# A change to a kernel

A Trainium2 kernel in raw Bass. Each change is traced through the code before it is run; then its result is given, and at the end why.

## The kernel

This version passes the check below. Parts that the changes do not touch are left out, as marked.

~~~python
import numpy as np
import concourse.bass as bass
from concourse import mybir
from contextlib import ExitStack
F32 = mybir.dt.float32
F32R = mybir.dt.float32r
ALU = mybir.AluOpType
ACT = mybir.ActivationFunctionType
AX = mybir.AxisListType
SEQ = 512
D = 256
NP = 16
# ... lines 13 to 17 left out
        self.last = None
    def wait(self, *tokens):
        for tok in tokens:
            if tok is None:
                continue
            sem, val = tok
            if self.passed.get(sem.name, 0) < val:
                self.passed[sem.name] = val
                self.ops.append(lambda e, s=sem, v=val: e.wait_ge(s, v))
    def do(self, fn, sem=None, wait=(), by=1):
        self.wait(*wait)
        if sem is None:
            self.ops.append(fn)
            return None
        self.counts[sem.name] = self.counts.get(sem.name, 0) + by
        self.ops.append(lambda e: fn(e).then_inc(sem, by))
        self.last = (sem, self.counts[sem.name])
        return self.last
# ... lines 36 to 41 left out
        self.lines = [Line({}) for _ in range(5)]
        for line in self.lines:
# ... lines 44 to 46 left out
    def sem(self, fresh=False):
        if self.spare and not fresh:
            return self.spare.pop(0)
        self.taken += 1
        return self.nc.alloc_semaphore(name=f"s{self.taken}")
    def sb(self, ctx, prefix):
        return lambda name, shape, dt=F32, side="left": ctx.enter_context(
            self.nc.sbuf_tensor(prefix + name, shape, dt, side=side))
    def all(self):
        return [line.last for line in self.lines[1:]]
# ... lines 57 to 60 left out
def phase1(core, NB, x_d, wqkv_d, wout_d, rel_d, id_d, wg_d, bg_d, al_d, xh_d, xl_d, s0_d, idx_d, cw_d, hooks):
    NG = NB * NP
    nc = core.nc
    sems = []
    def sem(name, **kw):
        sems.append(core.sem(**kw))
        return sems[-1]
    with ExitStack() as ctx:
        sb = core.sb(ctx, "a_")
        Wh = sb("Wh", [128, 2, 4096], F32R)
        Wl = sb("Wl", [128, 2, 4096], F32R)
        Oh_w = sb("Woh", [128, NP, D], F32R)
        Ol_w = sb("Wol", [128, NP, D], F32R)
        Xh = sb("Xh", [128, 2, 2, SEQ], F32R)
        Xl = sb("Xl", [128, 2, 2, SEQ], F32R)
        P = sb("P", [128, 10, SEQ])
        PT = sb("PT", [128, 10, SEQ])
# ... lines 78 to 85 left out
        X = sb("X", [128, 4, D])
        SO = sb("SO", [128, 4, D])
        ID = sb("ID", [128, 128])
# ... lines 89 to 94 left out
        HF = sb("HF", [128, 4])
# ... lines 96 to 100 left out
        ps = [ctx.enter_context(nc.psum_tensor(f"a_ps{i}", [128, 512], F32)) for i in range(8)]
# ... lines 102 to 104 left out
        s_x = [sem(f"x{i}") for i in range(2)]
# ... lines 106 to 117 left out
        s_pv, s_oh, s_ol = sem("pv"), sem("oh"), sem("ol")
        s_xm, s_g, s_ga, s_gi, s_gs = sem("xm"), sem("g"), sem("ga"), [sem(f"gi{i}") for i in range(3)], sem("gs")
        s_g2 = sem("g2")
        s_f, s_so = sem("f"), [sem("so0"), sem("so1")]
        SP, PE, DVE, AC, PO = core.lines
        T = {}
# ... lines 124 to 144 left out
        stage = [SO[:, 0:2, :], SO[:, 2:4, :]] + [PT[:, i, :].rearrange("p (a b) -> p a b", a=2) for i in range(4)]
# ... lines 146 to 164 left out
            T["wl", ch] = DVE.do(lambda e: e.tensor_tensor(lo, stage[sl], hi.bitcast(F32), ALU.subtract),
                                 s_wl, [T["w", n], T["wh", ch]])
# ... lines 167 to 183 left out
            T["rs", b] = PO.do(lambda e: e.tensor_tensor(RS[:, :], RS[:, :], HF[:, :], ALU.pow), s_rs,
                               [r, T["half"]])
        def norm_apply(b):
            for i in range(4):
                T["xn", b, i] = DVE.do(lambda e, i=i: e.tensor_scalar(
                    X[:, i, :], X[:, i, :], MV[:, i, 0:1], RS[:, i:i + 1], ALU.subtract, ALU.mult), s_xn,
                    [T["rs", b]])
# ... lines 191 to 225 left out
        def three(out, stat, mov, kts, sem_, waits, first=True, last=True):
# ... lines 227 to 298 left out
        UNITS = [[(0, 3, 0)], [(0, 2, 0), (0, 0, 384)], [(0, 1, 0), (1, 1, 256)], [(1, 3, 0)], [(1, 2, 0), (1, 0, 384)]]
        TUNITS = [[(0, 0)], [(0, 1), (0, 3)], [(0, 2), (1, 2)], [(1, 0)], [(1, 1), (1, 3)]]
# ... lines 301 to 483 left out
        for kt in range(2):
            x_transpose(0, kt)
            x_evac_hi(0, kt)
        for kt in range(2):
# ... lines 488 to 513 left out
        late = []
# ... lines 515 to 590 left out
        return T, sems
def phase2(core, NB, xh_d, xl_d, idx_d, cw_d, al_d, w1m_d, b1m_d, w2m_d, b2m_d, w1e_d, b1e_d, w2e_d, b2e_d, x_d, s0_d,
           x1_d, xn_d, rs_d):
    NT = NB * 24
    LEAD = 2
    nc = core.nc
    sems = []
    def sem(name, **kw):
        sems.append(core.sem(**kw))
# ... lines 600 to 617 stand in the diff
        B1 = sb("B1", [128, 5, 8], side="right")
        B2 = sb("B2", [128, 5, D])
# ... lines 620 to 629 left out
        R2 = sb("R2", [128, NB, 4])
        HF = sb("HF", [128, 4], side="right")
        CW = sb("CW", [128, NB, 2], side="right")
# ... lines 633 to 639 stand in the diff
        s_x = [sem(f"x{i}") for i in range(2)]
        s_b1 = [sem(f"b1{i}") for i in range(5)]
        s_b2 = [sem(f"b2{i}") for i in range(5)]
        s_cw, s_al, s_ix, s_xn = sem("cw"), sem("al"), sem("ix"), sem("xn")
# ... lines 644 to 646 left out
        s_o2, s_th, s_x1, s_bn, s_rs, s_sq, s_r2, s_hf, s_o3 = (sem(n) for n in (
            "o2", "th", "res", "bn", "rs", "sq", "r2", "hf", "o3"))
        s_wh, s_wl, s_a, s_bb = sem("wh"), sem("wl"), sem("a"), sem("bb")
        s_m1, s_ge, s_hh, s_hl, s_m2, s_yo = sem("m1"), sem("ge"), sem("hh"), sem("hl"), sem("m2"), sem("yo")
        SP, PE, DVE, AC, PO = core.lines
# ... lines 652 to 659 stand in the diff
        def expert(e, b, k):
            if (b, k) not in picked:
# ... lines 662 to 689 left out
        def load_w2(w, c=0):
# ... lines 691 to 696 left out
            t = SP.do(lambda e: e.dma_start(
                S2[:, :, :], w2e_d[bass.ds(expert(e, b, k - 1), 1), :, :].rearrange(
                    "a (t p) n -> p (a t) n", p=128)), s_w[1], [T.get(("stage2",)), T["ix"]], by=16)
            for c in range(4):
                T["w", w, 4 + c] = t
        def bufs(w):
# ... lines 703 to 709 stand in the diff
            if c < 4:
                cols = slice(256 * c, 256 * c + 256)
                (h, l), st = bufs(w)[0], S1[:, :, cols]
                h, l = h[:, :, cols], l[:, :, cols]
                T["wh", w, c] = PO.do(lambda e: e.tensor_scalar(h, st, 1.0, 1.0, ALU.mult, ALU.mult), s_wh,
                                      [T["w", w, c], last1])
                T["wl", w, c] = DVE.do(lambda e: e.tensor_tensor(l, st, h.bitcast(F32), ALU.subtract), s_wl,
                                       [T["wh", w, c], last1])
            else:
                rows = slice(2 * (c - 4), 2 * (c - 4) + 2)
                (h, l), st = bufs(w)[1], S2[:, rows, :]
                h, l = h[:, rows, :], l[:, rows, :]
                f = AL[:, 1:2] if k == 0 else CW[:, b, k - 1:k]
                ft = T["a"] if k == 0 else T["cw"]
                T["wh", w, c] = PO.do(lambda e: e.tensor_scalar(h, st, f, 1.0, ALU.mult, ALU.mult), s_wh,
                                      [T["w", w, c], ft, last2])
                T["wl", w, c] = DVE.do(lambda e: e.scalar_tensor_tensor(
                    out=l, in0=st, scalar=f, in1=h.bitcast(F32), op0=ALU.mult, op1=ALU.subtract), s_wl,
                    [T["wh", w, c], last2])
            if c == 3:
                T["stage1",] = T["wl", w, c]
            if c == 7:
                T["stage2",] = T["wl", w, c]
        def mm1(n):
# ... lines 734 to 737 left out
            js = slice(128 * j, 128 * j + 128)
# ... lines 739 to 747 stand in the diff
            T["m1", n] = tok
# ... lines 749 to 761 left out
        def mm2(n):
# ... lines 763 to 766 left out
            waits = [T["hh", n], T["hl", n], T["wh", v, 4 + j // 2], T["wl", v, 4 + j // 2]]
            if n % 24 == 0:
                waits.append(T.get(("yo", b - 2)))
# ... lines 770 to 793 left out
                T["yo", b] = T["yo", b, part.start] = DVE.do(lambda e, i=i, src_=src_: e.tensor_tensor(
                    YO[:, b % 2, i, :], src_, BB[:, b % 2, :], ALU.add), s_yo,
                    [T["m2", 24 * b + 23], T["bb", b], T.get(("y", b - 2)), T.get(("xn", b - 2))])
# ... lines 797 to 833 left out
            T["rs", p] = PO.do(lambda e: e.tensor_tensor(RS[:, part], RS[:, part], HF[:, part], ALU.pow), s_rs,
                               [r, T["hf"]])
# ... lines 836 to 838 left out
                T["xn", b] = T["xn", b, p] = DVE.do(lambda e, i=i: e.tensor_scalar(
                    XN[:, i, :], YO[:, b % 2, i, :], MV[:, i, 0:1], RS[:, i:i + 1], ALU.subtract, ALU.mult), s_xn,
                    [T["rs", p], T.get(("o2", b - 1)), T.get(("sq", b - 1))])
# ... lines 842 to 851 left out
            T["r2", b] = PO.do(lambda e: e.tensor_tensor(R2[:, b, :], R2[:, b, :], HF[:, :], ALU.pow), s_r2,
                               [T["r2a", b]])
# ... lines 854 to 856 left out
        def loads(T1):
# ... lines 858 to 862 left out
            SP.wait(T1["q", NP * NB - 1], T1["k", NP * NB - 2], T1["v", 4 * NB - 1, 3])
            load_w1(0)
            T["cw"] = SP.do(lambda e: e.dma_start(CW[:, :, :].rearrange("p b k -> p (b k)"),
# ... lines 866 to 872 stand in the diff
            T["b2", 0] = SP.do(lambda e: e.dma_start(B2[:, 4, :], b2m_d.partition_broadcast(128)), s_b2[4], by=16)
            for n in range(-LEAD, NT):
                if 0 <= n + LEAD < NT:
# ... lines 876 to 884 left out
                if n == 0:
                    PE.wait(*done)
# ... lines 887 to 908 left out
                if n % 24 == 16:
# ... lines 910 to 924 stand in the diff
def place(gr):
    per = [n * SEQ + 128 for _, n in GROUPS]
    tiles = [n * SEQ * 2 // 128 + 3 for _, n in GROUPS]
    return per[gr], 4 * sum(per[:gr]), tiles[gr], sum(tiles[:gr])
ROUTED = sum(4 * place(g)[0] for g in range(len(GROUPS)))
TILES = sum(place(g)[2] for g in range(len(GROUPS)))
PLAN = dict(
# ... lines 932 to 940 left out
    e1=[(45, (0,)), (58, (1,)), (71, (2,)), (84, (3,))],
    e2=[(86, (0, False)), (87, (1, False)), (98, (0, True)), (99, (1, True))],
    wo=[(90, (0,)), (91, (1,))],
    gate=[(102, ())], route=[(108, ())])
# ... lines 945 to 948 left out
SB, SC = tuple(range(10)), tuple(range(10))
# ... lines 950 to 956 stand in the diff
    nc = core.nc
    sems = []
    def sem(name, **kw):
        sems.append(core.sem(**kw))
# ... lines 961 to 1016 stand in the diff
        OI = sb("OI", [128, 4])
        EI = sb("EI", [1, 4], mybir.dt.uint32)
        CT = sb("CT", [1, 2, 4])
        PQ = sb("PQ", [128, 4, 4])
        SEL = sb("SEL", [128, 4, 2, 4])
# ... lines 1022 to 1036 stand in the diff
        ctx.close()
        s_ld = [sem(f"ld{i}") for i in range(20)]
        (s_c, s_w, s_tab) = (sem(n) for n in ("c", "w", "tab"))
        s_xa, s_xd, s_xe = sem("xa"), sem("xd"), sem("xe")
        s_xt, s_xh, s_xl = sem("xt"), sem("xh"), sem("xl")
        s_qkv, s_t12, s_ro, s_hi, s_lo, s_v = (sem(n) for n in ("qkv", "t12", "ro", "hi", "lo", "v"))
        s_a3, s_qt, s_kt = sem("a3"), sem("qt"), sem("kt")
        s_s, s_mx, s_m4, s_m4l, s_mt, s_ms, s_mr = (sem(n) for n in ("s", "mx", "m4", "m4l", "mt", "ms", "mr"))
        s_st, s_ex, s_mk, s_pv, s_os = (sem(n) for n in ("st", "ex", "mk", "pv", "os"))
        s_e1, s_rc, s_at = (sem(n) for n in ("e1", "rc", "at"))
        s_e2, s_e2h, s_e2l, s_wo, s_x2, s_sq, s_r2, s_xr = (sem(n) for n in (
            "e2", "e2h", "e2l", "wo", "x2", "sq", "r2", "xr"))
        s_xf, s_gl, s_g, s_ga, s_ps, s_sc, s_z = sem("xf"), sem("gl"), sem("g"), sem("ga"), sem("ps"), sem("sc", fresh=True), sem("z")
        s_dv, s_v2, s_ds, s_ar, s_av, s_rh, s_rl, s_dr, s_s1 = (sem(n) for n in (
            "dv", "v2", "ds", "ar", "av", "rh", "rl", "dr", "s1"))
        s_o1, s_o2, s_o3, s_o4 = (sem(n) for n in ("o1", "o2", "o3", "o4"))
# ... lines 1053 to 1136 stand in the diff
        def a1(b, kt):
            m = bank()
# ... lines 1139 to 1142 left out
            def after():
                hi, lo = XTh[:, kt, 1:SEQ + 1], XTl[:, kt, 1:SEQ + 1]
                old = [G(("ds", b - 1)), G(("dv", b - 1)), G(("qkv", b - 1))]
                T["xh", b, kt] = AC.do(lambda e: e.activation(hi, pX[m][:, :], ACT.Copy), s_xh, [tok, T["z0"]] + old)
                T["xl", b, kt] = DVE.do(lambda e: e.tensor_tensor(lo, pX[m][:, :], hi.bitcast(F32), ALU.subtract),
# ... lines 1148 to 1154 stand in the diff
        def three(out, stat, mov, kts, sem_, waits, start=True, stop=True):
            n = 0
# ... lines 1157 to 1169 left out
        def a2(b, i):
# ... lines 1171 to 1174 left out
            def after():
                qk = pX[m][:, 0:320].rearrange("p (h d) -> p h d", d=16)
# ... lines 1177 to 1183 stand in the diff
                    t = DVE.do(lambda e, o=o: e.scalar_tensor_tensor(
                        out=T2[:, :, 8 * o:8 * o + 8], in0=qk[:, :, 8 - 8 * o:16 - 8 * o], scalar=r, in1=sn[o],
                        op0=ALU.mult, op1=ALU.mult), s_t12, w)
                T["v", b, i] = AC.do(lambda e: e.activation(
                    VP[:, b % 3, i, :, 0:16], pX[m][:, 320:384].rearrange("p (h d) -> p h d", d=16), ACT.Copy,
                    scale=r), s_v, [t, T["vone"], G(("pv", 4 * (b - 3) + 3))])
                free[m] = [t, T["v", b, i]]
                T["ro", b, i] = PO.do(lambda e: e.tensor_tensor(RO[:, :, :], T1[:, :, :], T2[:, :, :], ALU.add), s_ro,
                                      [t, G(("lo", b, i - 1), G(("lo", b - 1, 3)))])
# ... lines 1193 to 1231 left out
                T["kt", H, x, 1] = DVE.do(lambda e: e.tensor_copy(KT[64:128, H % 3, 1 - x, 1, :], pX[m][64:128, :]),
                                          s_kt, w)
# ... lines 1234 to 1241 left out
        UNITS = group(3, 2, 1, 0)
        TUNITS = group(0, 1, 2, 3)
# ... lines 1244 to 1297 left out
        def c_scores(g, u):
            n, H = 10 * g + u, g // 2
            waits = [T["mr", H], G(("ex", n - NC)), T["mkt"], T["idb"]] + ktoks(H)
# ... lines 1301 to 1310 left out
            T["stn", n] = tok
            if u == 9:
                T["st", g] = tok
# ... lines 1314 to 1320 stand in the diff
            b, j = divmod(g, 4)
            for k in ks:
                for q in range(4):
                    u, c = pt_at[q // 2, q % 2, k]
                    n = 10 * g + u
                    last = k == 3 and q == 3
# ... lines 1327 to 1348 left out
                T["at", b, j] = T["atl"] = DVE.do(lambda e: e.tensor_tensor(
                    dst, src[:, :, :, 0:16], RC[:, :, :].unsqueeze(3).to_broadcast([128, 4, 4, 16]), ALU.mult), s_at,
                    [rc, G(("e2y", b - 1))])
# ... lines 1352 to 1388 left out
                T["x2", b, half] = DVE.do(lambda e: e.tensor_tensor(x, pX[m][:, :], x, ALU.add), s_x2,
                                          [tok, T["xe", b]])
# ... lines 1391 to 1432 left out
                    (lambda e: e.tensor_tensor(C2[:, :, :, :], C2[:, :, :, :], tri, ALU.mult), [T["tri"]]),
# ... lines 1434 to 1436 left out
                    (lambda e: e.tensor_scalar(MK[:, :, :], RK[:, :, :], 2.0, None, ALU.is_lt), [G(("pos", b - 1))],
                     lambda t: T.__setitem__(("mk", b), t)),
# ... lines 1439 to 1479 left out
                    (lambda e: e.tensor_tensor(PQ[:, :, :], pos, off, ALU.add), [tok, T["off"]]),
# ... lines 1481 to 1491 left out
                        (lambda e: e.tensor_copy(EI[:, :], OFF[0:1, :]), [G("zd")], lambda t: zeros(gr, t)),
# ... lines 1493 to 1511 left out
        def zeros(gr, t):
            for k in range(4):
                def go(e, k=k):
                    v = e.value_load(EI[0:1, k:k + 1], min_val=0, max_val=ROUTED - 128)
# ... lines 1516 to 1527 stand in the diff
                tok = three(pX[m][:, 256 * i:256 * i + 256], xcols(b, 2 * half + i),
                            lambda kt: (Wwh[:, kt, :], Wwl[:, kt, :]), (0, 1), s_dv, xtoks(b) + T["ww"] + free[m],
# ... lines 1530 to 1537 left out
        def d_scores(b, p, u):
            n = (b * 2 + p) * 5 + u
            m = bank()
            wait = xtoks(b) + free[m]
            for q, (h, k, c) in enumerate(LUNITS[u]):
# ... lines 1543 to 1546 left out
                tok = three(pX[m][:, c:c + w], lambda kt: (XTh[r, p, s], XTl[r, p, s]),
                            lambda kt: (XTh[r, p, t], XTl[r, p, t]), (0,),
                            s_ds, wait, start=q == 0)
                wait = [tok] if u == 2 else ()
            if p == 1 and u == 4:
                T["ds", b] = tok
            def after():
                for h, k, c in LUNITS[u]:
# ... lines 1555 to 1561 stand in the diff
            for k in ks:
                for h in range(2):
                    u, c = l_at[h, k]
                    hh = 2 * p + h
                    last = k == 3 and h == 1
# ... lines 1567 to 1592 left out
                T["s1", b, half] = DVE.do(lambda e: e.tensor_tensor(x, pX[m][:, :], x, ALU.add), s_s1,
                                          [tok, T["xd", b]])
# ... lines 1595 to 1600 left out
        at = [(o, fn, a) for fn, lst in PLAN.items() for o, a in lst]
# ... lines 1602 to 1607 left out
        slots = {}
        for slot, _, fn, a in sorted(want):
# ... lines 1610 to 1615 left out
        for b in range(NB):
# ... lines 1617 to 1619 left out
            on(NS * b + E_LOAD, e_load, b)
            for p, (o, o2) in enumerate(AV):
# ... lines 1622 to 1630 stand in the diff
            C = 0 <= gc < 4 * NB and uc in SC
            for step in ORDER:
# ... lines 1633 to 1640 left out
                if step == "H":
                    for f in todo:
                        nxt = f()
                        if nxt:
                            waiting.append(nxt)
                if step == "V":
                    if 0 <= gc < 4 * NB:
# ... lines 1648 to 1650 left out
                        if 3 in ks:
                            waiting.append(lambda gc=gc: c_out(gc))
                    for fn, a in more.get(s, []):
                        fn(*a)
                        if fn is d_av and a[2][-1] == 3:
                            waiting.append(lambda a=a: (d_hi(a[0], a[1]), lambda: d_lo(a[0], a[1]))[1])
# ... lines 1657 to 1667 stand in the diff
    sems = []
    def sem(name, **kw):
        sems.append(core.sem(**kw))
        return sems[-1]
    with ExitStack() as ctx:
        sb = core.sb(ctx, "d_")
# ... lines 1674 to 1677 left out
        NSG, NXS, NYS = 4, 3, 2
        SG = sb("SG", [128, NSG, 2, D])
        XS = sb("XS", [128, NXS, D])
        Xh = sb("Xh", [128, 2, 2, 128], F32R)
        Xl = sb("Xl", [128, 2, 2, 128], F32R)
        S = sb("S", [128, 2, 768])
        H = sb("H", [128, 2, 768])
# ... lines 1685 to 1687 left out
        Y = sb("Y", [128, 4, 2, D])
# ... lines 1689 to 1691 left out
        ID = sb("ID", [128, 128])
# ... lines 1693 to 1705 left out
        ps = [ctx.enter_context(nc.psum_tensor(f"d_ps{i}", [128, 512], F32)) for i in range(8)]
        NM = 4
# ... lines 1708 to 1714 left out
        s_c = [sem(f"c{i}") for i in range(8)]
        s_sg = [sem(f"sg{i}", fresh=i >= 9) for i in range(9 + NSG)]
        s_xs = [sem(f"xs{i}") for i in range(NXS)]
# ... lines 1718 to 1723 left out
        SP, PE, DVE, AC, PO = core.lines
# ... lines 1725 to 1728 left out
        def ld(i, dst, src):
            return SP.do(lambda e: e.dma_start(dst, src), s_c[i], by=16)
# ... lines 1731 to 1735 left out
        PER = 9
# ... lines 1737 to 1989 left out
        def finish(u, part=slice(0, 2)):
            A, R, X = (res(u, n)[:, part, :] for n in range(3))
            t = T["o1", u] = DVE.do(lambda e: e.tensor_tensor(A, A, R, ALU.mult), s_o, [T["g", u], T["res", 1, u]])
            T["o2", u] = DVE.do(lambda e: e.tensor_tensor(A, A, X, ALU.add), s_o, [t, T["res", 2, u]])
            rows = slice(256 * u + 128 * part.start, 256 * u + 128 * part.stop)
            T["out", u] = SP.do(lambda e: e.dma_start(out_d[rows, :].rearrange("(t p) d -> p t d", p=128), A),
                                s_out[u % 2], [T["o2", u]], by=16)
# ... lines 1997 to 2008 left out
        for n in range(PER):
            split_w(done)
            done += 1
            if n == 2:
                PE.wait(T["pki", 0])
# ... lines 2014 to 2050 left out
        for u in range(N0, NU):
# ... lines 2052 to 2054 left out
            combine(u)
            for part in (slice(0, 1), slice(1, 2)) if u + 1 == NU else (slice(0, 2),):
# ... lines 2057 to 2062 stand in the diff
    NB = 8
    xh, xl = scratch("t_xh", [NB, 128, 2, SEQ]), scratch("t_xl", [NB, 128, 2, SEQ])
    s0, idx, cw = scratch("t_s0", [NB * SEQ, D]), scratch("t_idx", [NB, 8], mybir.dt.uint32), scratch("t_cw", [NB, 2])
    x1, xn, rs = scratch("t_x1", [NB * SEQ, D]), scratch("t_xn", [NB * SEQ, D]), scratch("t_rs", [128, NB, 4])
    s1, x2 = scratch("t_s1", [NB * SEQ, D]), scratch("t_x2", [NB * SEQ, D])
# ... lines 2068 to 2071 left out
    core = Core(nc)
    start2, split2, rest2 = phase2(core, NB, xh, xl, idx, cw, A["alpha"], A["W1m"], A["b1m"], A["W2m"], A["b2m"],
                                   A["W1e"], A["b1e"], A["W2e"], A["b2e"], A["x"], s0, x1, xn, rs)
    hooks = {(-1, 2): [start2]}
    for n, c in enumerate((0, 4, 1, 5, 2, 6, 3, 7)):
# ... lines 2077 to 2087 stand in the diff
def consts():
    c = np.arange(SEQ)[None, :] - 384 - np.arange(128)[:, None]
    rel = np.where(c <= 0, c, -1e30).astype(np.float32)
    msk = np.where(c <= 0, 0.0, -1e30).astype(np.float32)
    mkt = np.where(np.arange(128)[None, :] >= np.arange(128)[:, None], 0.0, -1e30).astype(np.float32)
# ... lines 2093 to 2131 left out
~~~

## The check

Each version is built for the chip and then run in the instruction-level simulator with its race detector on. The run must end, and the outputs must be finite and agree with the reference within bounds. A version can fail by a data race, a semaphore race, a deadlock, NaN or inf, wrong values, a read of memory that it has not written, or a refusal by the build. The simulator fills memory that was never written with NaN and refuses most reads of bytes that still belong to an earlier tile. The race detector takes semaphore waits and drains, with what follows from them, as order. Queue order serves between TensorE's matmuls and transposes, except in the row-tile case below; on another engine it does not order a compute instruction's write after an earlier compute instruction's read, whatever the distance. It also counts as data races, when nothing orders them, two engines on one PSUM bank and 32-partition quadrant, reads included; two matmuls from different row tiles of one tiling mode into one bank and quadrant; and two Pool instructions in which different Q7 cores both read or both write the same 16 partitions, the cores being counted from each operand's start partition. A wait on an engine's compute instruction covers its earlier compute instructions. Most reads of SBUF or PSUM bytes last written under another tensor's name are refused, padding included.

## Change 1, to the kernel above

~~~diff
--- before.py
+++ after.py
@@ -600,18 +600,15 @@
         return sems[-1]
     with ExitStack() as ctx:
         sb = core.sb(ctx, "b_")
-        Xh = sb("Xh", [128, 2, 2, SEQ], F32R)
-        Xl = sb("Xl", [128, 2, 2, SEQ], F32R)
+        X = sb("X", [128, 2, 2, 2, SEQ], F32R)
         M1h = sb("M1h", [128, 2, 1024], F32R)
         M1l = sb("M1l", [128, 2, 1024], F32R)
         S1 = sb("S1", [128, 2, 1024])
         S2 = sb("S2", [128, 8, D])
         M2h = sb("M2h", [128, 8, D], F32R)
         M2l = sb("M2l", [128, 8, D], F32R)
-        E1h = sb("E1h", [128, 2, 2, 1024], F32R)
-        E1l = sb("E1l", [128, 2, 2, 1024], F32R)
-        E2h = sb("E2h", [128, 2, 8, D], F32R)
-        E2l = sb("E2l", [128, 2, 8, D], F32R)
+        E = [[sb(f"E1h{i}", [128, 2, 1024], F32R), sb(f"E1l{i}", [128, 2, 1024], F32R),
+              sb(f"E2h{i}", [128, 8, D], F32R), sb(f"E2l{i}", [128, 8, D], F32R)] for i in range(2)]
         H = sb("H", [128, 3, SEQ])
         HH = sb("HH", [128, 3, SEQ], F32R)
         HL = sb("HL", [128, 3, SEQ], F32R)
@@ -633,7 +630,7 @@
         AL = sb("AL", [128, 2], side="right")
         IX = sb("IX", [1, NB * 8], mybir.dt.uint32, side="right")
         ps = [ctx.enter_context(nc.psum_tensor(f"b_ps{i}", [128, 512], F32)) for i in range(7)]
-        pH, pY = ps[0:3], [ps[3:5], ps[5:7]]
+        pH, pY = ps[0:3], [ps[5:7], ps[3:5]]
         ctx.close()
         s_w = [sem(f"w{i}") for i in range(2)]
         s_w0 = [sem(f"w0{i}") for i in range(8)]
@@ -652,8 +649,8 @@
         T = {}
         def load_x(b):
             w = [T.get(("m1", (b - 2) * 24 + 23)), *spilled[b:b + 1]]
-            SP.do(lambda e: e.dma_start(Xh[:, b % 2, :, :].bitcast(F32), xh_d[b]), s_x[b % 2], w, by=16)
-            T["x", b] = SP.do(lambda e: e.dma_start(Xl[:, b % 2, :, :].bitcast(F32), xl_d[b]), s_x[b % 2], by=16)
+            SP.do(lambda e: e.dma_start(X[:, b % 2, 0, :, :].bitcast(F32), xh_d[b]), s_x[b % 2], w, by=16)
+            T["x", b] = SP.do(lambda e: e.dma_start(X[:, b % 2, 1, :, :].bitcast(F32), xl_d[b]), s_x[b % 2], by=16)
         order = [(b, k) for b in range(NB) for k in range(3)]
         def src(w):
             return (order[w][0], order[w][1] - 1) if order[w][1] else None
@@ -703,7 +700,8 @@
             k = order[w][1]
             if k == 0:
                 return (M1h[:, :, :], M1l[:, :, :]), (M2h[:, :, :], M2l[:, :, :])
-            return (E1h[:, k - 1, :, :], E1l[:, k - 1, :, :]), (E2h[:, k - 1, :, :], E2l[:, k - 1, :, :])
+            a, c, d, f = (x[:, :, :] for x in E[k - 1])
+            return (a, c), (d, f)
         def split(w, c):
             b, k = order[w]
             last1, last2 = T.get(("m1", 8 * (w - 3) + 7)), T.get(("m2", 8 * (w - 3) + 7))
@@ -739,9 +737,9 @@
             waits = [T["x", b], T["wh", v, j // 2], T["wl", v, j // 2], T.get(("ge", n - 3))]
             q = 0
             for kt in range(2):
-                for a, m in ((h, Xh), (h, Xl), (l, Xh)):
+                for a, m in ((h, 0), (h, 1), (l, 0)):
                     tok = PE.do(lambda e, a=a, m=m, kt=kt, q=q: e.matmul(
-                        pH[n % 3][:, :], a[:, kt, js], m[:, b % 2, kt, :], start=q == 0, stop=q == 5),
+                        pH[n % 3][:, :], a[:, kt, js], X[:, b % 2, m, kt, :], start=q == 0, stop=q == 5),
                         s_m1 if q == 5 else None, waits)
                     waits = ()
                     q += 1
@@ -866,7 +864,10 @@
                                                   cw_d.rearrange("b k -> (b k)").partition_broadcast(128)), s_cw, by=16)
             T["a"] = DVE.do(lambda e: e.tensor_scalar(AL[:, 1:2], AL[:, 0:1], 0.1, 1.0, ALU.max, ALU.min), s_a,
                             [T["al"]])
-        def rest(T1):
+        def store_rs(bs):
+            T["o3", bs.stop] = SP.do(lambda e: e.dma_start(rs_d[:, bs, :], R2[:, bs, :]), s_o3, [T["r2", bs.stop - 1]],
+                                     by=16)
+        def rest(T1, hooks):
             done = core.all()
             PE.wait(T1["pt", 5 * NP * NB - 1], T1["pt", 5 * NP * NB - 2], T1["ttr", 5 * NP * NB - 1])
             SP.wait(*done, T1["store", NB - 1])
@@ -910,15 +911,23 @@
                     bias2(b)
                 if b and n % 24 in tail:
                     tail[n % 24](b - 1)
+                if n == NT - 24:
+                    store_rs(slice(0, NB - 2))
+                for f in hooks.get(n, ()):
+                    f(T)
             halves = slice(0, 2), slice(2, 4)
+            n = 0
             for fns in ((y_evac, y_tanh), [lambda b, part, step=step: residual(b, step, part) for step in range(3)] +
                         [norm_stats], (norm_apply, squares)):
                 for part in halves:
                     for fn in fns:
                         fn(NB - 1, part)
+                        for f in hooks.get(("end", n), ()):
+                            f(T)
+                        n += 1
             rms(NB - 1)
-            T["o3"] = SP.do(lambda e: e.dma_start(rs_d, R2[:, :, :]), s_o3, [T["r2", NB - 1]], by=16)
-            T["end"] = core.all() + [T["y", b] for b in range(max(0, NB - 2), NB)] + [T["o2", NB - 1], T["o3"]]
+            store_rs(slice(NB - 2, NB))
+            T["end"] = core.all() + [T["y", b] for b in range(NB - 2, NB)] + [T["o2", NB - 1], T["o3", NB]]
             return T, sems
         return loads, lambda c: split(0, c), rest
 GROUPS = ((0, 6), (6, 2))
@@ -950,7 +959,7 @@
 SPV = (11, 12, 12, 12)
 ROWS = (24, 50)
 LAG = 31
-def phase3(core, before, NB, xn_d, rs_d, cos_d, sin_d, msk_d, mkt_d, pos_d, id_d, tri_d, g1_d, g2_d, wq_d, wk_d, wv_d, wo_d, gate_d,
+def phase3(core, NB, xn_d, rs_d, cos_d, sin_d, msk_d, mkt_d, pos_d, id_d, tri_d, g1_d, g2_d, wq_d, wk_d, wv_d, wo_d, gate_d,
            ww_d, wr_d, dec_d, la_d, tt_d, s1_d, x2_d, xs_d, row_d, wgt_d, cnt_d):
     GS = 13
     NS = 4 * GS
@@ -961,56 +970,42 @@
         return sems[-1]
     with ExitStack() as ctx:
         sb = core.sb(ctx, "c_")
+        DT = sb("DT", [128, 4, SEQ])
+        RH = sb("RH", [128, 2, SEQ], F32R)
+        RL = sb("RL", [128, 2, SEQ], F32R)
+        QA = sb("QA", [128, 4, 16, 64], F32R)
+        AR = sb("AR", [128, 7, SEQ])
+        V2 = AR[:, 5:7, :].rearrange("p a (b c) -> p (a b) c", b=2)
+        Wwl = sb("Wwl", [128, 2, D], F32R)
+        KA = sb("KA", [128, 4, 6, 64], F32R)
+        VP = sb("VP", [128, 3, 4, 4, 32])
+        T1 = sb("T1", [128, 20, 16])
+        T2 = sb("T2", [128, 20, 16])
+        RO = sb("RO", [128, 20, 16])
+        N4 = sb("N4", [128, 2, 4, 2, 4])
+        MT = sb("MT", [128, 2, 4, 2, 2, 4], F32R)
+        MSK = sb("MSK", [128, SEQ], mybir.dt.bfloat16)
+        MKT = sb("MKT", [128, 128], mybir.dt.bfloat16)
+        IDB = sb("IDB", [128, 128], mybir.dt.bfloat16)
+        KT = sb("KT", [128, 3, 2, 2, SEQ], F32R)
         QT = sb("QT", [128, 3, 4, SEQ], F32R)
-        KT = sb("KT", [128, 3, 2, 2, SEQ], F32R)
         NPT = 11
         PT = sb("PT", [128, NPT, SEQ])
-        QA = sb("QA", [128, 4, 16, 64], F32R)
-        KA = sb("KA", [128, 4, 6, 64], F32R)
-        VP = sb("VP", [128, 3, 4, 4, 32])
-        XTh = sb("XTh", [128, 2, SEQ + 1], F32R)
-        XTl = sb("XTl", [128, 2, SEQ + 1], F32R)
-        XA = sb("XA", [128, 4, D])
         XD = sb("XD", [128, 4, D])
-        XE = sb("XE", [128, 4, D])
-        V2 = sb("V2", [128, 4, D])
-        AR = sb("AR", [128, 5, SEQ])
-        RH = sb("RH", [128, 2, SEQ], F32R)
-        RL = sb("RL", [128, 2, SEQ], F32R)
+        Wrh = sb("Wrh", [128, 2, D], F32R)
+        Wrl = sb("Wrl", [128, 2, D], F32R)
         OS = sb("OS", [128, 2, SEQ])
         AT = sb("AT", [128, 4, D])
         ATh = sb("ATh", [128, 2, SEQ], F32R)
         ATl = sb("ATl", [128, 2, SEQ], F32R)
+        XE = sb("XE", [128, 4, D])
         XF = sb("XF", [128, 2, SEQ])
-        DT = sb("DT", [128, 4, SEQ])
-        MSK = sb("MSK", [128, SEQ], mybir.dt.bfloat16)
-        MKT = sb("MKT", [128, 128], mybir.dt.bfloat16)
-        IDB = sb("IDB", [128, 128], mybir.dt.bfloat16)
-        Wqh = sb("Wqh", [128, 2, 384], F32R)
-        Wql = sb("Wql", [128, 2, 384], F32R)
-        Wwh = sb("Wwh", [128, 2, D], F32R)
-        Wwl = sb("Wwl", [128, 2, D], F32R)
-        Wrh = sb("Wrh", [128, 2, D], F32R)
-        Wrl = sb("Wrl", [128, 2, D], F32R)
         Woh = sb("Woh", [128, 2, D], F32R)
         Wol = sb("Wol", [128, 2, D], F32R)
-        GW = sb("GW", [128, 2, 4])
-        T1 = sb("T1", [128, 20, 16])
-        T2 = sb("T2", [128, 20, 16])
-        RO = sb("RO", [128, 20, 16])
-        COS = sb("COS", [128, 4, 16])
-        SIN = sb("SIN", [128, 4, 16])
-        ID = sb("ID", [128, 128])
-        N4 = sb("N4", [128, 2, 4, 2, 4])
-        MT = sb("MT", [128, 2, 4, 2, 2, 4], F32R)
         MS = sb("MS", [16, SEQ])
-        R1 = sb("R1", [128, NB, 4])
         RC = sb("RC", [128, 4, 4])
         SS = sb("SS", [128, 4])
         R2 = sb("R2", [128, 4])
-        HF = sb("HF", [128, 4])
-        G12 = sb("G12", [128, 2, 2])
-        GV = sb("GV", [128, 8])
         RK = sb("RK", [128, 4, 4])
         MK = sb("MK", [128, 4, 4])
         OFF = sb("OFF", [128, 4])
@@ -1022,15 +1017,30 @@
         WG = sb("WG", [128, 4, 2])
         RW = sb("RW", [128, 4, 2])
         RWI = sb("RWI", [128, 4, 2], mybir.dt.uint32)
+        ONE = sb("ONE", [128, 128])
         LOW = sb("LOW", [128, 128])
-        ONE = sb("ONE", [128, 128])
         ZT = sb("ZT", [128, D])
         EX = sb("EX", [128, 4, 4])
         C1 = sb("C1", [128, 4, 4, 4])
         C2 = sb("C2", [128, 4, 4, 4])
-        TR = sb("TR", [128, 4, 4])
         SM = sb("SM", [128, 3, 4])
         CB = sb("CB", [128, 4, 4])
+        sb("pad2", [128, 160], side="right")
+        ID = sb("ID", [128, 128], side="right")
+        COS = sb("COS", [128, 4, 16], side="right")
+        SIN = sb("SIN", [128, 4, 16], side="right")
+        XA = sb("XA", [128, 4, D], side="right")
+        XTh = sb("XTh", [128, 2, SEQ + 1], F32R, side="right")
+        XTl = sb("XTl", [128, 2, SEQ + 1], F32R, side="right")
+        Wqh = sb("Wqh", [128, 2, 384], F32R, side="right")
+        Wql = sb("Wql", [128, 2, 384], F32R, side="right")
+        Wwh = sb("Wwh", [128, 2, D], F32R, side="right")
+        GW = sb("GW", [128, 2, 4], side="right")
+        R1 = sb("R1", [128, NB, 4], side="right")
+        HF = sb("HF", [128, 4], side="right")
+        G12 = sb("G12", [128, 2, 2], side="right")
+        GV = sb("GV", [128, 8], side="right")
+        TR = sb("TR", [128, 4, 4], side="right")
         ps = [ctx.enter_context(nc.psum_tensor(f"c_ps{i}", [128, 512], F32)) for i in range(8)]
         NC, NX = 2, 3
         pS, pC, pO, pX = ps[0:2], ps[2:2 + NC], ps[2 + NC], ps[3 + NC:]
@@ -1053,84 +1063,116 @@
         SP, PE, DVE, AC, PO = core.lines
         T = {}
         G = T.get
-        for line in core.lines:
-            line.wait(*before)
-        def ld(i, dst, src):
-            return SP.do(lambda e: e.dma_start(dst, src), s_ld[i], by=16)
+        before = []
+        s_w2 = sem("w2")
+        def ld(i, dst, src, *w):
+            return SP.do(lambda e: e.dma_start(dst, src), s_ld[i], w, by=16)
         def rows(b):
             return slice(b * SEQ, (b + 1) * SEQ)
         def load_tok(dst, src, b, sem_, *w):
             return SP.do(lambda e: e.dma_start(dst, src[rows(b), :].rearrange("(t p) d -> p t d", p=128)), sem_, w,
                          by=16)
-        T["xa", 0] = load_tok(XA[:, :, :], xn_d, 0, s_xa)
-        T["id"] = ld(0, ID[:, :], id_d)
-        T["g1"] = ld(1, G12[:, 0, :], g1_d)
-        T["g2"] = ld(2, G12[:, 1, :], g2_d)
-        st_q = PT[:, 0:2, 0:384]
-        st_w, st_r, st_o = PT[:, 2, :], PT[:, 3, :], PT[:, 4, :]
-        st_g = PT[:, 5, 0:8].rearrange("p (a b) -> p a b", a=2)
-        st_p = PT[:, 6, :]
-        tq = ld(3, st_q[:, :, 0:256], wq_d.rearrange("(t p) n -> p t n", p=128))
-        tk = ld(4, st_q[:, :, 256:320], wk_d.rearrange("(t p) n -> p t n", p=128))
-        tv = ld(5, st_q[:, :, 320:384], wv_d.rearrange("(t p) n -> p t n", p=128))
-        T["rs"] = ld(6, R1[:, :, :], rs_d)
-        T["cos"] = ld(7, COS[:, :, :], cos_d)
-        T["sin"] = ld(8, SIN[:, :, :], sin_d)
-        tw = ld(9, st_w.rearrange("p (a b) -> p a b", a=2), ww_d.rearrange("(t p) n -> p t n", p=128))
-        tdc = ld(10, GV[:, 0:4], dec_d.partition_broadcast(128))
-        tla = ld(11, GV[:, 4:8], la_d.partition_broadcast(128))
-        tps = ld(12, st_p, pos_d)
-        tm = ld(13, PT[:, 7, :], msk_d)
-        tr = ld(14, st_r.rearrange("p (a b) -> p a b", a=2), wr_d.rearrange("(t p) n -> p t n", p=128))
-        to = ld(15, st_o.rearrange("p (a b) -> p a b", a=2), wo_d.rearrange("(t p) n -> p t n", p=128))
-        tg = ld(16, st_g, gate_d.rearrange("(t p) n -> p t n", p=128))
-        T["tri"] = ld(17, TR[:, :, :], tri_d)
-        tn = ld(18, PT[:, 8, 0:128], mkt_d)
-        T["low"] = ld(19, LOW[:, :], tt_d[:, 204:332])
-        s_w2 = sem("w2")
-        T["msk"] = DVE.do(lambda e: e.tensor_copy(MSK[:, :], PT[:, 7, :]), s_w2, [tm])
-        T["mkt"] = DVE.do(lambda e: e.tensor_copy(MKT[:, :], PT[:, 8, 0:128]), s_w2, [tn])
-        T["idb"] = DVE.do(lambda e: e.tensor_copy(IDB[:, :], ID[:, :]), s_w2, [T["id"]])
         def pool(fn, sem_=s_c, *w):
             return PO.do(fn, sem_, w)
-        for t in (QA, KA, KT):
-            T["z", t.name] = pool(lambda e, t=t: e.memset(t[:].bitcast(F32), 0.0))
-        T["one"] = pool(lambda e: e.memset(KA[:, :, :, 48:50].bitcast(F32), 1.0), s_c, T["z", KA.name])
-        T["half"] = pool(lambda e: e.memset(HF[:, :], -0.5))
-        T["vone"] = pool(lambda e: e.memset(VP[:, :, :, :, 16:32], 1.0))
-        T["z0"] = pool(lambda e: e.memset(XTh[:, :, 0:1].bitcast(F32), 0.0))
-        T["z1"] = pool(lambda e: e.memset(XTl[:, :, 0:1].bitcast(F32), 0.0))
-        T["ones"] = pool(lambda e: e.memset(ONE[:, :], 1.0))
-        T["zt"] = pool(lambda e: e.memset(ZT[:, :], 0.0))
         def split(hi, lo, st, scale, *w):
             a = PO.do(lambda e: e.tensor_scalar(hi, st, scale, 1.0, ALU.mult, ALU.mult), s_w, w)
             c = DVE.do(lambda e: e.scalar_tensor_tensor(out=lo, in0=st, scalar=scale, in1=hi.bitcast(F32),
                                                         op0=ALU.mult, op1=ALU.subtract), s_w2, (a,) + w)
             return [a, c]
-        T["wq"] = []
-        for kt in range(2):
-            T["wq"] += split(Wqh[:, kt, :], Wql[:, kt, :], st_q[:, kt, :], G12[:, 0, kt:kt + 1], tq, tk, tv, T["g1"])
-        T["ww"] = split(Wwh[:, :, :].rearrange("p a b -> p (a b)"), Wwl[:, :, :].rearrange("p a b -> p (a b)"),
-                        st_w, 1.0, tw)
-        T["wr"] = split(Wrh[:, :, :].rearrange("p a b -> p (a b)"), Wrl[:, :, :].rearrange("p a b -> p (a b)"),
-                        st_r, 1.0, tr)
-        T["wo"] = split(Woh[:, :, :].rearrange("p a b -> p (a b)"), Wol[:, :, :].rearrange("p a b -> p (a b)"),
-                        st_o, 1.0, to)
-        T["gw"] = [DVE.do(lambda e, kt=kt: e.tensor_scalar(GW[:, kt, :], st_g[:, kt, :], G12[:, 1, kt:kt + 1], None,
-                                                           ALU.mult), s_w2, [tg, T["g2"]]) for kt in range(2)]
-        e0 = AC.do(lambda e: e.activation(GV[:, 0:4], GV[:, 0:4], ACT.Exp, scale=-1.0), s_tab, [tdc])
-        d0 = DVE.do(lambda e: e.tensor_scalar(GV[:, 0:4], GV[:, 0:4], 1.0, None, ALU.add), s_w2, [e0])
-        d1 = DVE.do(lambda e: e.reciprocal(GV[:, 0:4], GV[:, 0:4]), s_w2, [d0])
-        e1 = AC.do(lambda e: e.activation(GV[:, 0:4], GV[:, 0:4], ACT.Ln), s_tab, [d1])
-        for h in range(4):
-            e2 = AC.do(lambda e, h=h: e.activation(DT[:, h, :], st_p, ACT.Exp, scale=GV[:, h:h + 1],
-                                                   bias=GV[:, 4 + h:5 + h]), s_tab, [e1, tla, tps])
-            T["dt", h] = PO.do(lambda e, h=h: e.affine_select(
-                out=DT[:, h, :], in_=DT[:, h, :], compare_op=ALU.is_ge, fill=0.0, base=-1, pattern=[[1, SEQ]],
-                channel_multiplier=-1), s_w, [e2])
-        T["stage"] = [PO.last, DVE.last, e2]
+        st_q = AR[:, 0:2, 0:384]
+        st_w, st_p = AR[:, 2, :], AR[:, 3, :]
+        st_g = AR[:, 1, 384:392].rearrange("p (a b) -> p a b", a=2)
+        st_r, st_o, st_m, st_n = PT[:, 0, :], PT[:, 1, :], PT[:, 2, :], PT[:, 3, 0:128]
+        def flat(x):
+            return x[:, :, :].rearrange("p a b -> p (a b)")
+        def halves(x):
+            return x.rearrange("(t p) n -> p t n", p=128)
+        def prep_loads(P2):
+            before.append(P2)
+            for m in range(NX):
+                free[m] = [P2["yo", NB - 2]]
+            T["xa", 0] = load_tok(XA[:, :, :], xn_d, 0, s_xa, P2["o2", 0])
+            T["id"] = ld(0, ID[:, :], id_d)
+            w = [P2["wl", 3 * NB - 1, 3], P2["wl", 3 * NB - 1, 7]]
+            T["tq"] = [ld(3, st_q[:, :, 0:256], halves(wq_d), *w), ld(4, st_q[:, :, 256:320], halves(wk_d)),
+                       ld(5, st_q[:, :, 320:384], halves(wv_d))]
+            T["g1"] = ld(1, G12[:, 0, :], g1_d)
+            T["g2"] = ld(2, G12[:, 1, :], g2_d)
+            for b in range(NB - 2):
+                T["rs", b] = ld(6, R1[:, 0:NB - 2, :], rs_d[:, 0:NB - 2, :], P2["o3", NB - 2]) if b == 0 else T["rs", 0]
+            T["cos"] = ld(7, COS[:, :, :], cos_d)
+            T["sin"] = ld(8, SIN[:, :, :], sin_d)
+            T["tw"] = ld(9, st_w.rearrange("p (a b) -> p a b", a=2), halves(ww_d))
+            T["dec"] = ld(10, GV[:, 0:4], dec_d.partition_broadcast(128))
+            T["la"] = ld(11, GV[:, 4:8], la_d.partition_broadcast(128))
+            T["tp"] = ld(12, st_p, pos_d)
+            T["tg"] = ld(16, st_g, halves(gate_d))
+            T["tri"] = ld(17, TR[:, :, :], tri_d)
+            T["z0"] = pool(lambda e: e.memset(XTh[:, :, 0:1].bitcast(F32), 0.0))
+            T["z1"] = pool(lambda e: e.memset(XTl[:, :, 0:1].bitcast(F32), 0.0))
+            T["half"] = pool(lambda e: e.memset(HF[:, :], -0.5))
+        def prep_wq(P2):
+            T["wq"] = []
+            for kt in range(2):
+                T["wq"] += split(Wqh[:, kt, :], Wql[:, kt, :], st_q[:, kt, :], G12[:, 0, kt:kt + 1], *T["tq"], T["g1"])
+        def prep_ka(P2):
+            PO.wait(P2["m2", 8 * (3 * NB - 3) + 7])
+            T["z", KA.name] = pool(lambda e: e.memset(KA[:].bitcast(F32), 0.0))
+            T["one"] = pool(lambda e: e.memset(KA[:, :, :, 48:50].bitcast(F32), 1.0), s_c, T["z", KA.name])
+            T["vone"] = pool(lambda e: e.memset(VP[:, :, :, :, 16:32], 1.0))
+        def prep_qa(P2, i):
+            PO.wait(P2["m1", 8 * (3 * NB - 3) + 7])
+            T["z", QA.name] = pool(lambda e: e.memset(QA[:, i, :, :].bitcast(F32), 0.0))
+        def prep_kt(P2, i):
+            PO.wait(P2["m2", 8 * (3 * NB - 2) + 7])
+            T["z", KT.name] = pool(lambda e: e.memset(KT[:, i, :, :, :].bitcast(F32), 0.0))
+        def prep_ww(P2):
+            T["ww"] = split(flat(Wwh), flat(Wwl), st_w, 1.0, T["tw"])
+        def prep_gate(P2):
+            T["gw"] = [DVE.do(lambda e, kt=kt: e.tensor_scalar(GW[:, kt, :], st_g[:, kt, :], G12[:, 1, kt:kt + 1], None,
+                                                               ALU.mult), s_w2, [T["tg"], T["g2"]]) for kt in range(2)]
+        def prep_decay(P2):
+            e0 = AC.do(lambda e: e.activation(GV[:, 0:4], GV[:, 0:4], ACT.Exp, scale=-1.0), s_tab, [T["dec"]])
+            d0 = DVE.do(lambda e: e.tensor_scalar(GV[:, 0:4], GV[:, 0:4], 1.0, None, ALU.add), s_w2, [e0])
+            d1 = DVE.do(lambda e: e.reciprocal(GV[:, 0:4], GV[:, 0:4]), s_w2, [d0])
+            e1 = AC.do(lambda e: e.activation(GV[:, 0:4], GV[:, 0:4], ACT.Ln), s_tab, [d1])
+            AC.wait(P2["m1", 8 * (3 * NB - 3) - 1])
+            for h in range(4):
+                e2 = AC.do(lambda e, h=h: e.activation(DT[:, h, :], st_p, ACT.Exp, scale=GV[:, h:h + 1],
+                                                       bias=GV[:, 4 + h:5 + h]), s_tab, [e1, T["la"], T["tp"]])
+                T["dt", h] = PO.do(lambda e, h=h: e.affine_select(
+                    out=DT[:, h, :], in_=DT[:, h, :], compare_op=ALU.is_ge, fill=0.0, base=-1, pattern=[[1, SEQ]],
+                    channel_multiplier=-1), s_w, [e2])
+            T["stage"] = [PO.last, DVE.last, e2]
+        def prep_late(P2):
+            done = [P2["m2", 24 * NB - 1]]
+            T["tr"] = ld(14, st_r.rearrange("p (a b) -> p a b", a=2), halves(wr_d), *done)
+            T["to"] = ld(15, st_o.rearrange("p (a b) -> p a b", a=2), halves(wo_d))
+            T["tm"] = ld(13, st_m, msk_d)
+            T["tn"] = ld(18, st_n, mkt_d)
+            PO.wait(*done)
+            T["wr"] = split(flat(Wrh), flat(Wrl), st_r, 1.0, T["tr"])
+            T["msk"] = DVE.do(lambda e: e.tensor_copy(MSK[:, :], st_m), s_w2, [T["tm"]])
+            T["mkt"] = DVE.do(lambda e: e.tensor_copy(MKT[:, :], st_n), s_w2, [T["tn"]])
+            T["idb"] = DVE.do(lambda e: e.tensor_copy(IDB[:, :], ID[:, :]), s_w2, [T["id"]])
+        def prep_banks(P2):
+            PE.wait(P2["yo", NB - 1], P2["ge", 24 * NB - 1])
+        def prep_last(P2):
+            for line in core.lines:
+                line.wait(*P2["end"])
+            T["low"] = ld(19, LOW[:, :], tt_d[:, 204:332])
+            T["rs", NB - 2] = T["rs", NB - 1] = SP.do(
+                lambda e: e.dma_start(R1[:, NB - 2:NB, :], rs_d[:, NB - 2:NB, :]), s_ld[6], by=16)
+            T["ones"] = pool(lambda e: e.memset(ONE[:, :], 1.0))
+            T["zt"] = pool(lambda e: e.memset(ZT[:, :], 0.0))
+            T["wo"] = split(flat(Woh), flat(Wol), st_o, 1.0, T["to"])
+            T["stage2"] = [PO.last, DVE.last]
+            for x in (OFF, OI):
+                for k in range(4):
+                    T["off"] = DVE.do(lambda e, x=x, k=k: e.memset(x[:, k:k + 1], float(place(0)[1] + place(0)[0] * k)),
+                                      s_g)
         free = [[] for _ in range(NX)]
-        turn = [0]
+        turn = [NX - 1]
         def bank():
             turn[0] += 1
             return turn[0] % NX
@@ -1148,7 +1190,7 @@
                                         s_xl, [T["xh", b, kt], T["z1"]] + old)
                 free[m] = [T["xl", b, kt]]
                 if kt == 1 and b + 1 < NB:
-                    T["xa", b + 1] = load_tok(XA[:, :, :], xn_d, b + 1, s_xa, tok)
+                    T["xa", b + 1] = load_tok(XA[:, :, :], xn_d, b + 1, s_xa, tok, before[0]["o2", b + 1])
             return after
         def xtoks(b):
             return [T["xh", b, 0], T["xh", b, 1], T["xl", b, 0], T["xl", b, 1], T["z0"], T["z1"]]
@@ -1177,7 +1219,7 @@
                 r = R1[:, b, i:i + 1]
                 cos = COS[:, i:i + 1, :].to_broadcast([128, 20, 16])
                 sn = [SIN[:, i:i + 1, 8 * o:8 * o + 8].to_broadcast([128, 20, 8]) for o in range(2)]
-                w = [tok, T["rs"], T["cos"], T["sin"], G(("ro", b, i - 1), G(("ro", b - 1, 3)))]
+                w = [tok, T["rs", b], T["cos"], T["sin"], G(("ro", b, i - 1), G(("ro", b - 1, 3)))]
                 DVE.do(lambda e: e.scalar_tensor_tensor(out=T1[:, :, :], in0=qk, scalar=r, in1=cos, op0=ALU.mult,
                                                         op1=ALU.mult), s_t12, w)
                 for o in range(2):
@@ -1314,7 +1356,7 @@
         def c_exp(g, u):
             n = 10 * g + u
             old = n - NPT
-            w = [T["stn", n]] + (T["stage"] if n < NPT else [T["pv", old // 10]])
+            w = [T["stn", n]] + (T["stage2"] if n < NPT else [T["pv", old // 10]])
             T["ex", n] = AC.do(lambda e: e.activation(PT[:, n % NPT, :], pC[n % NC][:, :], ACT.Exp, scale=0.25),
                                s_ex, w)
         def c_pv(g, ks):
@@ -1516,12 +1558,8 @@
                     return e.dma_start(xs_d[bass.ds(v, 128), :], ZT[:, :])
                 T["zd"] = SP.do(go, s_z, [t, T["zt"]], by=16)
         ends = [b + n for b, n in GROUPS]
-        for x in (OFF, OI):
-            for k in range(4):
-                T["off"] = DVE.do(lambda e, x=x, k=k: e.memset(x[:, k:k + 1], float(place(0)[1] + place(0)[0] * k)),
-                                  s_g)
         def d_load(b):
-            T["xd", b] = load_tok(XD[:, :, :], xn_d, b, s_xd, G(("o1", b - 1)))
+            T["xd", b] = load_tok(XD[:, :, :], xn_d, b, s_xd, G(("o1", b - 1)), before[0]["o2", b])
         def d_v(b, half):
             m = bank()
             for i in (0, 1):
@@ -1555,7 +1593,7 @@
                     w = SEQ - 128 * k
                     T["ar", n] = DVE.do(lambda e, h=h, c=c, w=w: e.tensor_tensor(
                         AR[:, u, c:c + w], pX[m][:, c:c + w], DT[:, 2 * p + h, 0:w], ALU.mult), s_ar,
-                        [tok, T["dt", 2 * p + h], T["av", b, 0] if p else G(("av", b - 1, 1))])
+                        [tok, T["dt", 2 * p + h], *T["stage"], T["av", b, 0] if p else G(("av", b - 1, 1))])
                 free[m] = [T["ar", n]]
             return after
         def d_av(b, p, ks):
@@ -1622,9 +1660,9 @@
                 on(NS * b + o, d_av, b, p, (0,))
                 on(NS * b + o2, d_av, b, p, (1, 2, 3))
         waiting = []
-        first = min(slots)
-        for s in range(first, max(slots) + 2):
-            todo, waiting = waiting, []
+        def slot(s):
+            todo = list(waiting)
+            waiting.clear()
             g, u = divmod(s, GS)
             gc, uc = divmod(s - LAG, GS)
             B = 0 <= g < 4 * NB and u in SB
@@ -1657,11 +1695,18 @@
                 if step == "M" and s in slots:
                     fn, a = slots[s]
                     waiting.append(fns[fn](*a))
-        while waiting:
-            waiting = [f for f in [g() for g in waiting] if f]
-        T["o5"] = SP.do(lambda e: e.dma_start(cnt_d, CT[:, :, :].rearrange("p a b -> p (a b)")), s_o3, [T["ct"]], by=16)
-        T["end"] = core.all() + [T["o5"], T["rt", NB - 1], T["o2", NB - 1], T["o1", NB - 1], T["sc", NB - 1], T["zd"]]
-        return T, sems
+        def finish():
+            while waiting:
+                todo = [g() for g in waiting]
+                waiting[:] = [f for f in todo if f]
+            T["o5"] = SP.do(lambda e: e.dma_start(cnt_d, CT[:, :, :].rearrange("p a b -> p (a b)")), s_o3, [T["ct"]],
+                            by=16)
+            T["end"] = core.all() + [T["o5"], T["rt", NB - 1], T["o2", NB - 1], T["o1", NB - 1], T["sc", NB - 1],
+                                     T["zd"]]
+            return T, sems
+        prep = dict(loads=prep_loads, wq=prep_wq, ka=prep_ka, qa=prep_qa, kt=prep_kt, ww=prep_ww, gate=prep_gate,
+                    decay=prep_decay, late=prep_late, banks=prep_banks, last=prep_last)
+        return prep, slot, (min(slots), max(slots) + 2), finish
 def phase4(core, before, xs_d, cnt_d, row_d, wgt_d, tt_d, x1_d, s1_d, x2_d, y_d, w1_d, w2_d, w3_d, g2_d, out_d, s_out):
     NT = TILES
     nc = core.nc
@@ -2057,6 +2102,29 @@
                 gate(u, part)
                 finish(u, part)
         SP.wait(*[T["out", u] for u in (NU - 2, NU - 1)])
+def head3(NB, prep, slot, first):
+    n = 24 * NB
+    hooks = {}
+    def at(key, fn, *a):
+        hooks.setdefault(key, []).append(lambda T: fn(T, *a))
+    at(n - 17, prep["loads"])
+    at(n - 16, prep["wq"])
+    at(n - 16, prep["ka"])
+    for i in range(4):
+        at(n - 16 + i // 2, prep["qa"], i)
+    at(n - 15, prep["ww"])
+    at(n - 14, prep["gate"])
+    at(n - 13, prep["decay"])
+    at(n - 8, prep["kt"], 0)
+    at(n - 7, prep["kt"], 1)
+    at(n - 6, prep["kt"], 2)
+    for s in range(first, -20):
+        at(n - 14 + 14 * (s - first) // (-20 - first), lambda T, s=s: slot(s))
+    at(("end", 3), prep["late"])
+    at(("end", 3), prep["banks"])
+    for s in range(-20, -7):
+        at(("end", s + 23), lambda T, s=s: slot(s))
+    return hooks
 def build(nc, A, out):
     def scratch(name, shape, dt=F32):
         return nc.dram_tensor(name, shape, dt, kind="Internal").ap()
@@ -2077,11 +2145,17 @@
         hooks[divmod(1 + n, 5)] = [lambda T, c=c: split2(c)]
     T1, sems = phase1(core, NB, A["x"], A["wqkv"], A["wout"], A["rel"], A["idn"], A["w_gate"], A["b_gate"], A["alpha"],
                       xh, xl, s0, idx, cw, hooks)
-    T2, sems2 = rest2(T1)
     core.spare += sems
-    T3, _ = phase3(core, T2["end"], NB, xn, rs, A["cos"], A["sin"], A["msk"], A["mkt"], A["pos"], A["idn"], A["tri"],
-                   A["g1"], A["g2"], A["wq"], A["wk"], A["wv"], A["wo"], A["gate"], A["ww"], A["wr"], A["dec"], A["la"],
-                   A["tt"], s1, x2, xs, row, wgt, cnt)
+    prep, slot, (first, last), finish3 = phase3(
+        core, NB, xn, rs, A["cos"], A["sin"], A["msk"], A["mkt"], A["pos"], A["idn"], A["tri"], A["g1"], A["g2"],
+        A["wq"], A["wk"], A["wv"], A["wo"], A["gate"], A["ww"], A["wr"], A["dec"], A["la"], A["tt"], s1, x2, xs, row,
+        wgt, cnt)
+    T2, sems2 = rest2(T1, head3(NB, prep, slot, first))
+    for s in range(-7, last):
+        if s == 3:
+            prep["last"](T2)
+        slot(s)
+    T3, _ = finish3()
     core.spare += sems2
     phase4(core, T3["end"], xs, cnt, row, wgt, A["tt"], x1, s1, x2, y, A["w1"], A["w2"], A["w3"], A["g2"], out, s_out)
     core.play()
~~~

### Trace

**1. Hunks in order.**
- Phase 2: `Xh`, `Xl` become one `X`, and the four E tensors become per-slot lists `E[i]`.
- `pY` swaps to `[ps[5:7], ps[3:5]]`.
- `load_x`, `bufs` and `mm1` are re-indexed.
- `store_rs` splits the rs store (`s_o3`), and `rest` runs hooks.
- Phase 3: SBUF is re-laid, with early tensors on the right behind `pad2`, and `V2` becomes a view of `AR[:, 5:7]`.
- The preamble becomes `prep_*` functions, and the entry waits on `before` go.
- `T["rs"]` is keyed by batch, `c_exp` waits on `stage2`, `ar` waits on `stage`, and `xa`/`xd` wait on `o2`.
- The slot loop becomes `slot(s)` plus `finish`, `head3` places the work, and `build` drives it.

**2. Phase 2 renames.** `X[:, b % 2, 0]` is the hi half and `X[:, b % 2, 1]` the lo half. `mm1` pairs (h,0), (h,1), (l,0), the same three products as before. `E[k - 1]` unpacks to E1h, E1l, E2h, E2l, and `bufs` returns `(a, c), (d, f)`, which matches. The deferred lambda binds `m=m`.

**3. Do the new layouts collide while phase 2 still runs?** Left offsets per partition in phase 2 are:
- X 0–16384 (slot 0 ends at 8192); M1h/M1l 16384–32768
- S1 32768–40960; S2 40960–49152; M2h/M2l 49152–65536
- E[0] 65536–98304; E[1] 98304–131072
- H to 137216; HH to 143360; HL to 149504

Phase 3 has:
- DT 0–8192; RH/RL to 16384; QA to 32768
- AR to 47104; Wwl to 49152
- KA to 55296; VP to 61440; T1, T2, RO, N4 to 65536
- MT, MSK, MKT, IDB to 67584; KT to 92160; QT to 116736
- PT to 139264; XD to 143360; Wrh/Wrl to 147456

Each pair is tested next.

**4. DT over X slot 0.** The last even batch is 6, with mm1 n = 144..167. `AC.wait(P2["m1", 8 * (3 * NB - 3) - 1])` is m1 167. Batch 7 loads into slot 1. The overlap is closed by that wait.

**5. QA over M1.** The last k=0 weight is w=21, n = 168..175. `prep_qa` waits on m1 175 and runs at n = 176 and 177. The slots start at n = 178, so the single key `T["z", QA.name]` already names the last of four Pool memsets, and a wait on it covers the earlier three.

**6. KA, VP, T1, T2, RO over M2.** `PO.wait(P2["m2", 175])` precedes the KA and VP memsets. T1 and T2 are written on DVE after `tok`, a PE matmul queued later than m2 175; a wait on it covers PE's earlier instructions. DVE queue order is not needed.

**7. KT over E[0].** w=22 ends at n = 183. `prep_kt` waits on m2 183 and runs at 184..186. Which early slot first writes KT stands in left-out lines.

**8. AR and Wwl over S1/S2.** The first staging DMA carries `P2["wl", 23, 3]` and `P2["wl", 23, 7]`; each wl waited on its wh, so the Pool reads are finished too. The later DMAs sit behind those waits on SP, and a DMA is issued only after them. Is wl(23,7) emitted by n = 175? Split w reuses the buffers of w-3, so split 23 can follow m1/m2 167; eight chunks at 168..175 would fit, but the scheduling lines are left out. Wwl is written by DVE, which last read S2 itself; `T["tw"]` goes back to SP's wait on wl, so the write after read is ordered by semaphore. `st_g` at AR row 1, 384:392 misses `st_q` columns 0:384.

**9. Staging against later AR writes.** `T["stage"]` is taken in `prep_decay` at n = 179, after wq (176), ww (177) and gate (178). `PO.last` and `DVE.last` therefore cover every reader of rows 0..3, and e2 covers AC's reads of `st_p`. `d_scores` adds `*T["stage"]`. V2 occupies rows 5 and 6, which hold no staging; `d_v` matmuls wait on `T["ww"]`, which follows the S2 reads.

**10. The tail region.** `prep_late` runs at ("end", 3). SP waits on m2 191, then writes PT 0..3 over E[1]. PO waits likewise before Wrh over HL, and DVE's Wrl waits on the PO half. MSK and MKT wait on DMAs behind m2 191; IDB follows them on DVE, whose queue has already passed those waits. QT covers part of E[1], so a write there ahead of weight 23's reads of those bytes would collide; from -20 on, PE's `prep_banks` wait precedes the transposes feeding it. The left-out PLAN decides the earliest QT slot.

**11. PSUM.** pX is ps[5:8]. Batch 6 uses `pY[0]` = ps[5:7], batch 7 uses ps[3:5], and pH uses ps[0:3]. `free[m] = [P2["yo", NB - 2]]` holds the first three uses until batch 6 is evacuated. pS, pC and pO lie in ps[0:5], behind `PE.wait(P2["yo", NB - 1], P2["ge", 24 * NB - 1])`. End index 3 comes after y_evac (0, 2) and y_tanh (1, 3) for both halves, so yo 7 is the second half's token. No bank and quadrant is held by two engines unordered. Whether the tail has emitted all of yo 6 by n = 175 is in left-out lines.

**12. Hook counts.** End functions number 4 + 8 + 4 = 16, indices 0..15. Slots -20..-8 map to 3..15, so none is dropped, and `build` resumes at -7. For s < -20 the key is at most n-1 = 191. `turn = [NX - 1]` makes the first bank 0.

**13. Semaphores.** `s_o3` is raised to 16, then 32. SP itself waits for 16 in `prep_loads` before it issues the second store, so the partial increments that the Trainium skill's DMA page warns of cannot mix. `s_ld[6]` has the same shape: its second DMA follows SP's wait on `P2["end"]`, whose `core.all()` includes DVE work through slot -8. DVE's wait for 16 in a2(0) comes before that if a2(0) is placed among the early slots, which PLAN must show. Between batches the `o2` stores are serialised, since the next batch's XN write waits on the previous batch's o2. Reused phase 1 semaphores are first raised after the chain through wl 23.

**14. DRAM reads.** xn batch b is read behind o2 b for xa and xd. rs batches 0..5 follow o3 6, whose store waits on r2 5; batches 6 and 7 are loaded in `prep_last`, after o3 8. a2 waits on `T["rs", b]`.

**15. Right side and space.** Phase 2's printed right tensors take 160+16+64+8+256 = 504 bytes, 544 if padded to 32, and `pad2` reserves 640. The rest of phase 2's left side is not printed, so its distance from the new right tensors cannot be formed.

**16. Deadlock.** Every wait of phases 1 to 3 names a token already created when the wait is emitted, so those waits all point backwards in one emission order and no cycle can form among them. `stage2` is set at s = 3, while `c_exp` starts at slot 31.

**17. Weighing.** No printed line yields a fault. The riskiest new access is the set of Pool memsets and DMAs over weights that phase 2 has just stopped reading; the QA memset is closed by `PO.wait(P2["m1", 8 * (3 * NB - 3) + 7])`, and AR by the two wl waits. The offsets meet the buffer borders exactly. What remains is the hidden PLAN against QT and KT, where a miss would be a data race. The forecast is a pass.

Verdict before the run: it passes the check (chance of passing: 77 in 100).

### Result

The version passed the check.

## Why change 1 passed

A near version failed with a data race:

~~~text
RaceCondition: Single-core race (core 0)
WRITE(c_KT) without proper synchronization with prior op READ(b_E1h1) which is PE instruction #12590, but this WRITE is only synchronized with PE instructions through #12549.
Prior Instruction I-18904 :  PE Matmult out=[dt.float32@b_ps2_set:[[512, 128], [1, 512]]] in=[dt.float32r@b_X_set+3072:[[4096, 128], [1, 512]], dt.float32r@b_E1h1_set+512:[[2048, 128], [1, 128]]] start_tensor_calc=False stop_tensor_calc=False tile_size=(128, 128) tile_position=(0, 0) 
Current Instruction I-56317 :  PL Memset out=[dt.float32@c_KT_set:[[6144, 128], [1, 2048]]] mode=Const constant=0  update:S[s72]++1
~~~

From that version to this one (the hunks that bear on the fault; 6 others are left out):

~~~diff
--- before.py
+++ after.py
@@ -983,10 +983,11 @@
         T2 = sb("T2", [128, 20, 16])
         RO = sb("RO", [128, 20, 16])
-        Wwh = sb("Wwh", [128, 2, D], F32R)
         N4 = sb("N4", [128, 2, 4, 2, 4])
         MT = sb("MT", [128, 2, 4, 2, 2, 4], F32R)
-        sb("pad", [128, 128])
+        MSK = sb("MSK", [128, SEQ], mybir.dt.bfloat16)
+        MKT = sb("MKT", [128, 128], mybir.dt.bfloat16)
+        IDB = sb("IDB", [128, 128], mybir.dt.bfloat16)
+        KT = sb("KT", [128, 3, 2, 2, SEQ], F32R)
         QT = sb("QT", [128, 3, 4, SEQ], F32R)
-        KT = sb("KT", [128, 3, 2, 2, SEQ], F32R)
         NPT = 11
         PT = sb("PT", [128, NPT, SEQ])
@@ -1128,12 +1125,9 @@
             T["z", QA.name] = pool(lambda e: e.memset(QA[:, i, :, :].bitcast(F32), 0.0))
         def prep_kt(P2, i):
-            PO.wait(P2["m2", 8 * (3 * NB - 2) + 7] if i == 0 else P2["m1", 8 * (3 * NB - 1) + 7])
+            PO.wait(P2["m2", 8 * (3 * NB - 2) + 7])
             T["z", KT.name] = pool(lambda e: e.memset(KT[:, i, :, :, :].bitcast(F32), 0.0))
         def prep_ww(P2):
             T["ww"] = split(flat(Wwh), flat(Wwl), st_w, 1.0, T["tw"])
-        def prep_masks(P2):
-            T["msk"] = DVE.do(lambda e: e.tensor_copy(MSK[:, :], st_m), s_w2, [T["tm"]])
-            T["mkt"] = DVE.do(lambda e: e.tensor_copy(MKT[:, :], st_n), s_w2, [T["tn"]])
-            T["idb"] = DVE.do(lambda e: e.tensor_copy(IDB[:, :], ID[:, :]), s_w2, [T["id"]])
+        def prep_gate(P2):
             T["gw"] = [DVE.do(lambda e, kt=kt: e.tensor_scalar(GW[:, kt, :], st_g[:, kt, :], G12[:, 1, kt:kt + 1], None,
                                                                ALU.mult), s_w2, [T["tg"], T["g2"]]) for kt in range(2)]
~~~

The easiest place to break is the Pool memset of KT while phase 2's expert matmuls still run. From the printed shapes KT fills bytes 67584–92160 per partition, inside E[0] (65536–98304). E[0] is last read by weight 22, so `PO.wait(P2["m2", 8 * (3 * NB - 2) + 7])`, m2 183, covers every reader; a wait on a PE instruction covers its earlier ones.

In the near version Wwh and the 512-byte `sb("pad", [128, 128])` stood before QT, and QT before KT. KT then began at 93184, and slot 0 ended at 101376, 3072 bytes into E1h1 (98304–106496). Slot 0 still waited only on m2 183, while weight 23 reads E1h1 in m1 184–191. The message names that pair: Pool memset I-56317 on c_KT at offset 0, and matmul I-18904 reading b_E1h1, PE #12590 against a wait reaching #12549. Its ps2, `b_X_set+3072` and `+512` fit m1 188 (likely).

By count the near slot 2 also ended at 117760, past E2h1's start at 114688, but behind m1 191, which PE issues after m2 184–186, the readers of those bytes (not in the message).

The deciding rule, from the check and the message: a write needs semaphore order after another engine's earlier read of those bytes. Placing KT before QT makes m2 183 sufficient for all three slots.

On a chip. No chip run of this version is shown, and a pass in the simulator leaves that open.

The trace in hindsight. Steps 3 and 7 decide it: KT at 67584–92160, all within E[0], behind m2 183. Step 17 calls the Pool memsets and DMAs over just-read weights the riskiest, which takes in KT, but names a closing wait only for QA and AR.

Step 3, "Each pair is tested next": false. RH/RL over X slot 1 (8192–16384), MT over E[0] (65536–66048) and XD over HH (139264–143360) get no test.

Step 13, "Reused phase 1 semaphores are first raised after the chain through wl 23": false. In `prep_loads` the xa 0 and id DMAs stand before the DMA that carries the wl waits, and the z0, z1 and half memsets carry no wait.

Step 17, "The offsets meet the buffer borders exactly": false for KT and QT. KT starts 2048 bytes after E[0]'s start and ends 6144 before its end; QT runs 92160–116736 across 98304.

The first KT write, QT's earliest slot, split 23's timing, yo 6's emission, a2(0)'s slot and the right-side room rested on left-out lines. The result settles them for the simulator only.

To carry over. When a later phase's buffers are laid over a running phase's weights, compute each slot's byte range and check that its wait covers the last reader of those bytes in every old tensor in that range, including one it only partly enters.
